# A change to a kernel

A Trainium2 kernel in raw Bass. Each change is traced through the code before it is run; then its result is given, and at the end why.

## The inputs

From the reference program:

~~~python
kernel_name = 'mk_gnn_preln_d4_gnn_r8_26c93a'
~~~

The reference program's inputs, by name, type and shape:

~~~text
x: float32 [6250, 128]
src: int32 [106250]
dst: int32 [106250]
edge_attr_128: float32 [106250, 128]
edge_attr_64: float32 [106250, 64]
L0_gnn_mW1: float32 [320, 128]
L0_gnn_mb1: float32 [128]
L0_gnn_mW2: float32 [128, 128]
L0_gnn_mb2: float32 [128]
L0_gnn_mW3: float32 [128, 128]
L0_gnn_mb3: float32 [128]
L0_gnn_uW1: float32 [256, 128]
L0_gnn_ub1: float32 [128]
L0_gnn_uW2: float32 [128, 128]
L0_gnn_ub2: float32 [128]
L0_gnn_gamma: float32 [128]
L0_gnn_beta: float32 [128]
L1_gnn_W: float32 [128, 128]
L1_gnn_b: float32 [128]
L2_gnn_lin_w: float32 [128, 128]
L2_gnn_lin_b: float32 [128]
L2_gnn_w1: float32 [128, 256]
L2_gnn_b1: float32 [256]
L2_gnn_w2: float32 [256, 128]
L2_gnn_b2: float32 [128]
L3_gnn_W1: float32 [128, 128]
L3_gnn_b1: float32 [128]
L3_gnn_W2: float32 [128, 128]
L3_gnn_b2: float32 [128]
~~~

## The kernel

This version passes the check below. Parts that the changes do not touch are left out, as marked.

~~~python
from contextlib import ExitStack
import concourse.bass as bass
from concourse import mybir
from concourse.alu_op_type import AluOpType as ALU
F32 = mybir.dt.float32
BF16 = mybir.dt.bfloat16
F16 = mybir.dt.float16
I32 = mybir.dt.int32
ACT = mybir.ActivationFunctionType
AX = mybir.AxisListType
RMAX = bass.bass_isa.ReduceOp.max
N = 6250
# ... lines 13 to 18 left out
LANES = 128
TG = 7
GE = TG * LANES
GROUPS = -(-E // GE)
TILES = GROUPS * TG
LAST = GROUPS - 1
LAST_E = E - LAST * GE
LAST_T = LAST_E // LANES
LAST_R = LAST_E % LANES
W = 64
CH = 7
NT = -(-N // LANES)
NP = NT * LANES
NCH = NT // CH
CN = CH * LANES
FULL_T = N // LANES
FIRST_SWEEP = 0
SWEEPS = NP // W
PAIRS = (GROUPS + 1) // 2
NPW = NP + W
TILE_LOW = (0, 4, 10, 16, 24, 30, 38)
TILE_END = (12, 20, 28, 38, 46, 54, 64)
TILE_D = [z - a for a, z in zip(TILE_LOW, TILE_END)]
# ... lines 42 to 48 stand in the diff
OUTSIDE = -3000.0
HB_BITS = 7
PADS_FROM = 96
PAD_SRC = NP - 1
PAD_DST = 30000
LN_EPS = 1e-5
class At:
    def __init__(self, c, b, t, known, u=None, r=None):
        self.c, self.b, self.t, self.known, self.u, self.r = c, b, t, known, u, r
    def had(self, n):
        return self.known is None or self.known >= n
    def has(self, n):
        return self.known is None or self.known + n < GROUPS
class Steps:
    def __init__(self, sem, **counts):
        self.sem, self.total, self.until = sem, 0, {}
        for step, count in counts.items():
            self.total += count
            self.until[step] = self.total
    def begin(self, n):
        return (n - 1) * self.total + 1
    def after(self, step, n):
        return (n - 1) * self.total + 1 + self.until[step]
class Chain:
    def __init__(self, eng, sem):
        self.eng, self.sem, self.n = eng, sem, 0
    def link(self, instruction):
        self.n += 1
        instruction.then_inc(self.sem, 1)
        self.eng.wait_ge(self.sem, self.n)
def gnn_kernel(nc, x, src_g, dst_g, src_rows, dst_rows, edge_attr_128, edge_attr_64_t,
# ... lines 80 to 82 left out
    with ctx:
# ... lines 84 to 91 left out
        table1 = dram("table1", (NP, F))
# ... lines 93 to 98 left out
        X = sb("X", [LANES, NT, F])
# ... lines 100 to 114 left out
        before = sb("before", [LANES, LANES], BF16)
# ... lines 116 to 150 left out
        ER, A1, A2, A3 = (tiled(i) for i in range(1, 5))
# ... lines 152 to 163 left out
        P2 = [POOLED[:, 8 * GE + i * 192:8 * GE + (i + 1) * 192].bitcast(BF16) for i in range(4)]
        P2_stage = POOLED[:, 0:GE * 3 // 2].bitcast(BF16).rearrange("p (t i f) -> p t i f", i=3, f=F)
        rest2 = pooled(4)[1]
        DIS = H[:, :, :].rearrange("p t f -> p (t f)")
        SE = R[1][:, 0:GE // 2].bitcast(BF16).rearrange("p (g e) -> p g e", g=TG)
        earlier = sb("earlier", [LANES, TG])
        to_spare = sb("to_spare", [LANES, TG])
        move = sb("move", [LANES, TG])
        left_rel = sb("left_rel", [LANES, TG])
        src_rows_g = GA[0][0:GROUPS, :, :].rearrange("p g f -> p (g f)").bitcast(I32)
        dst_rows_g = GA[1][0:GROUPS, :, :].rearrange("p g f -> p (g f)").bitcast(I32)
        src_f = pooled(2)[0][0:GROUPS, :]
        dst_f = pooled(2)[1][0:GROUPS, :]
        part_of = pooled(3)[0][:, 0:TILES].bitcast(I32)
        dst_t = pooled(3)[1][:, 0:TILES]
        was_left = pooled(4)[0][:, 0:TILES]
        is_left = pooled(4)[1][:, 0:TILES]
        LN = [{"six": sb(f"ln_six{i}", [LANES, CH, 6]), "mv": sb(f"ln_mv{i}", [LANES, CH, 2]),
               "var": sb(f"ln_var{i}", [LANES, CH]), "root": sb(f"ln_root{i}", [LANES, CH]),
               "scale": sb(f"ln_scale{i}", [LANES, CH]), "shift": sb(f"ln_shift{i}", [LANES, CH])} for i in range(4)]
        rows = A2
        out0 = [(GA[b], ER[b]) for b in range(2)]
# ... lines 186 to 191 stand in the diff
        PS = ctx.enter_context(nc.psum_tensor("PS", [F, 8 * 512], F32))
        def bank(i, rows, cols, at=0):
            return PS[0:rows, i * 512 + at:i * 512 + at + cols]
        def tiles(i, rows=LANES, inner=F):
            return bank(i, rows, TG * F).rearrange("p (g f) -> p g f", f=F)[:, :, 0:inner]
        def built(i, n):
            return PS[:, i * 512:(i + n) * 512].rearrange("p (s c) -> p s c", c=512)[:, :, 0:SUB * W].rearrange(
                "p s (h d) -> p s h d", d=W)
        IN_BANK = 512 // F
        PQ = bank(2, LANES, CH * 2 * F).rearrange("p (g f) -> p g f", f=2 * F)
        LOW_ROW, LOW_ALL = bank(6, 1, GROUPS), bank(6, LANES, GROUPS, 128)
        MOST = bank(6, 1, LANES, 256)
        AGG, AGG1 = bank(6, F, W), bank(5, F, W)
        HIST = bank(6, NT, LANES, 128)
        TURNED = [bank(6, LANES, NT, 256 + 64 * i) for i in range(1)]
        SCALE_ROW = bank(6, NT, LANES, 384)
        HISTT = bank(6, LANES, NT, W)
        IOTA = bank(7, LANES, W)
        KEYS = HALF_HI * max(TILE_D)
        IOTA_WORDS = bank(7, LANES, KEYS // 2, W).bitcast(I32)
        IOTA16 = bank(7, LANES, KEYS // 2, W).bitcast(F16)
        iota_long = R[0][:, 0:KEYS].bitcast(I32)
        iota16 = R[1][:, 0:KEYS // 2].bitcast(F16)
        WIN_NODE = bank(7, LANES, GROUPS, W + KEYS // 2)
        def sems(prefix, names):
            return {n: sem(f"{prefix}_{n}") for n in names.split()}
# ... lines 218 to 226 left out
        st = sems("st", "counted stored turned copied done")
        tables_stored, counts1_in, counts4_in = (slot_sems(n) for n in ("tables_stored", "counts1_in", "counts4_in"))
# ... lines 229 to 231 left out
        hs = sems("hs", "in done added")
        e0 = sems("e0", "idx onehot onehot_t x1_win x1 g1 x2 y2 g2 agg added")
        e1 = sems("e1", "idx onehot agg added")
        cb = sems("cb", "keyed built copied")
        count_turned, count_stored = slot_sems("count_turned"), slot_sems("count_stored")
        pair_in = slot_sems("pair_in", 4)
        d2 = sems("d2", "used done z tails")
        e3 = sems("e3", "idx onehot msg_in msg agg added")
        acc_done = [sem(f"acc_done{i}") for i in range(4)]
        gathered, attr_in, rows_in, window_in = (slot_sems(n) for n in ("gathered", "attr_in", "rows_in", "window_in"))
        PASS = ((GROUPS + 1) // 2, GROUPS // 2)
        SLOT_CHUNKS = ((NCH + 1) // 2, NCH // 2)
        x0 = Steps(sem("general0"), rel=1, masks=2, loaded=16 * 3 + 1, masks_t=1, x1=1, g1=1, x2=1, y2=1, g2=1,
                   agg=1, added=1)
        x1 = Steps(sem("general1"), rel=1, masks=2, loaded=1, agg=1, added=1)
        x2 = Steps(sem("general2"), loaded=16 * 2, rel=1, masks=2, first_of=2, earlier=1, move=1, idx=1, pick=1,
                   picked=1, rows=1, rows_out=1, sent=1)
        general_moved = sem("general_moved")
        x3 = Steps(sem("general3"), rel=1, masks=2, loaded=32 + 1, msg_in=1, msg=1, agg=1, added=1)
        LN_STEPS = "var root shift applied"
        ln, ln_c = sems("ln", LN_STEPS), sems("ln_c", LN_STEPS)
        def after_norms(phases, s, steps=ln, bufs=0):
            return {**s, "ln": steps, "before": phases * NCH, "bufs": bufs}
# ... lines 255 to 261 stand in the diff
        def first_weights():
            yield w_pq[:, 0:F], mW1[0:F, :]
            yield w_pq[:, F:2 * F], mW1[F:2 * F, :]
            for row, v in ((r_beta, beta), (r_ub2, ub2)):
                yield row[:, :], v.rearrange("(a f) -> a f", a=1).to_broadcast([LANES, F])
        def weights():
            for b in range(2):
                yield L[b][W:F, :], mW1[2 * F:2 * F + FE, :]
            yield w_m2[:, :], mW2
            yield w_m3[:, :], mW3
            yield w_uh[:, :], uW1[0:F, :]
            yield w_ua[:, :], uW1[F:2 * F, :]
            yield w_u2[:, :], uW2
            yield w_g[:, :], gW
            yield w_lin[:, :], lin_w
            yield w_z1[:, :], w1
            for h in range(2):
                yield w_z2[:, h, :], w2[h * F:(h + 1) * F, :]
            yield w_s1[:, :], sW1
            yield w_s2[:, :], sW2
            for col, v in ((c_mb1, mb1), (c_mb3, mb3), (c_ub1, ub1), (c_sb1, sb1)):
                yield col[:, :], v.rearrange("(p a) -> p a", a=1)
            for h in range(2):
# ... lines 285 to 291 left out
        def node_rows(t, k):
            return t[k * CN:(k + 1) * CN, :].rearrange("(t p) f -> p t f", p=LANES)
        def chunk(buf, k):
            return buf[:, k * CH:(k + 1) * CH, :]
        def tile_of(buf, k, j):
            return buf[:, k * CH + j, :]
# ... lines 298 to 307 left out
        def over_groups(eng, body):
# ... lines 309 to 311 left out
            with eng.Fori(1, last) as t:
# ... lines 313 to 316 left out
        def over_fours(eng, body):
# ... lines 318 to 320 left out
                        body(At(4 * u + r, r % 2, 2 * u + r // 2, None if known is None else known + r, u, r))
            four(0, 0)
            with eng.Fori(1, GROUPS // 4) as u:
                four(u, None)
            four(GROUPS // 4, GROUPS // 4 * 4)
        HALVES = ((0, SPLIT), (SPLIT, NT))
        HALF_CHUNKS = (range(0, SPLIT // CH), range(SPLIT // CH, NCH))
        def over_counts(eng, four):
            four(0, 0)
            with eng.Fori(1, PAIRS // 4) as u:
                four(u, None)
        def over_chunks(eng, *stages):
            most = max(lag for lag, _ in stages)
            for i in range(NCH + most):
                for lag, stage in stages:
                    k = i - lag
                    if 0 <= k < NCH:
                        stage(k, k % 2, lambda n, k=k: k >= n)
        def slot_count(k, per):
            return (k // 2 + 1) * 16 * per
        def part_from_waits(eng):
            eng.sem_inc(waits_passed, 1)
# ... lines 343 to 348 stand in the diff
            with eng.If(any_left > 0):
                with eng.Fori(FIRST_SWEEP, SWEEPS) as s:
                    with eng.Fori(0, LAST) as c:
                        body(s, c, (s - FIRST_SWEEP) * GROUPS + c + 1, None)
                    body(s, LAST, (s - FIRST_SWEEP) * GROUPS + LAST + 1, LAST)
                if steps:
                    eng.wait_ge(steps.sem, steps.begin((SWEEPS - FIRST_SWEEP) * GROUPS + 1))
        block = ctx.enter_context(nc.Block())
        @block.sync
        def _(sp):
            sp.wait_ge(pads_set, 3)
            for flat, to in ((dst_rows, dst_rows_g), (src_rows, src_rows_g)):
                sp.dma_start(to[0:LAST, :], flat[:, 0:LAST * GE].rearrange("a (c e) -> (a c) e", e=GE)
                             ).then_inc(idx_in, 16)
                sp.dma_start(to[LAST:GROUPS, 0:LAST_E], flat[:, LAST * GE:E]).then_inc(idx_in, 16)
            for k in range(NCH - 1):
                sp.dma_start(chunk(X, k), node_rows(x, k)).then_inc(x_in, 16)
            k = NCH - 1
            sp.dma_start(X[:, k * CH:FULL_T, :], x[k * CN:FULL_T * LANES, :].rearrange("(t p) f -> p t f", p=LANES)
                         ).then_inc(x_in, 16)
            sp.dma_start(X[0:N - FULL_T * LANES, FULL_T, :], x[FULL_T * LANES:N, :]).then_inc(x_in, 16)
            for to, frm in first_weights():
# ... lines 371 to 373 left out
            def nodes0(k, b, had):
                sp.wait_ge(n0["p_out"], k + 1)
                sp.wait_ge(n0["q_out"], k + 1)
                sp.dma_start(node_rows(src_table0, k), out0[b][0][:, :, :]).then_inc(tables_stored[b], 16)
                sp.dma_start(node_rows(dst_table0, k), out0[b][1][:, :, :]).then_inc(tables_stored[b], 16)
            over_chunks(sp, (0, nodes0))
# ... lines 380 to 385 left out
            def edges0(a):
                if a.had(2):
                    sp.wait_ge(e0["onehot_t"], a.c - 1)
                    sp.wait_ge(e0["x1_win"], a.c - 1)
                load0(a.c, a.b, a.known, rows_in[a.b], attr_in[a.b])
            over_groups(sp, edges0)
            def general0(s, c, n, known):
                sp.wait_ge(x0.sem, x0.after("masks", n))
                load0(c, 0, known, x0.sem, x0.sem)
            general_path(sp, general0, x0)
            sp.wait_ge(st["counted"], 1)
            for r in range(3):
                sp.dma_start(stats[r:r + 1, :].rearrange("a (h l) -> (a h) l", l=LANES), hist[:, r, :]
                             ).then_inc(st["stored"], 16)
            sp.wait_ge(st["stored"], 16 * 3)
            sp.wait_ge(e0["x1_win"], GROUPS)
            sp.wait_ge(e0["onehot_t"], GROUPS)
            def counts1(k, b, had):
                if had(2):
                    sp.wait_ge(n1a["agg"], k - 1)
                for i in range(2):
                    sp.dma_start(counts[b][i], stats[i:i + 1, k * CN:(k + 1) * CN].to_broadcast([F, CN])
# ... lines 408 to 415 stand in the diff
            def turn_counts(a):
                if a.r not in (1, 3) and a.known != LAST:
                    return
                slot, q = a.r // 2, 2 * a.u + a.r // 2
                sp.wait_ge(cb["copied"], len(PASSES) * (a.c + 1))
                part_from_waits(sp)
                if a.had(4):
                    sp.wait_ge(count_stored[slot], 16 * a.u)
                part_from_waits(sp)
                sp.dma_start_transpose(TURN[:, slot, :, :], COUNT[:, slot, :, :].rearrange("p h d -> p (h d)")
                                       ).then_inc(count_turned[slot], 16)
                sp.wait_ge(count_turned[slot], 16 * a.u + 16)
                part_from_waits(sp)
                sp.dma_start(edge_counts[bass.ds(q * LANES, LANES), :],
                             TURN[:, slot, :, :].rearrange("p h l -> p (h l)")).then_inc(count_stored[slot], 16)
            over_fours(sp, turn_counts)
            for slot in range(2):
                sp.wait_ge(count_stored[slot], 16 * (PAIRS // 2))
            def nodes2(k, b, had):
                sp.wait_ge(n2["out"], k + 1)
                sp.dma_start(node_rows(table2, k), table_stage[:, :, :]).then_inc(n2["stored"], 16)
                sp.dma_start(node_rows(sums, k), table_stage[:, :, :]).then_inc(n2["stored"], 16)
                sp.wait_ge(n2["low"], k + 1)
                sp.dma_start(parts2[k * CN:(k + 1) * CN, :].rearrange("(t p) f -> p t f", p=LANES),
                             P2_stage.rearrange("p t i f -> p t (i f)")).then_inc(n2["stored"], 16)
            over_chunks(sp, (0, nodes2))
            sp.wait_ge(scale_row, 1)
            sp.dma_start(stats[3:4, :].rearrange("a (h l) -> (a h) l", l=LANES), hist[:, 4, :]).then_inc(st["stored"], 16)
            sp.wait_ge(st["stored"], 16 * 4)
            sp.dma_start(DIS, stats[3:4, :].to_broadcast([F, NP])).then_inc(scale_in, 16)
            sp.wait_ge(n2["stored"], 48 * NCH)
# ... lines 447 to 454 left out
            def counts2(h):
# ... lines 456 to 466 left out
                for k in HALF_CHUNKS[h]:
                    if k >= 2:
                        sp.wait_ge(d2["tails"], k - 1)
                    sp.dma_start(GA[k % 2][:, :, :], node_rows(sums, k)).then_inc(sums_in[k % 2], 16)
            for h in range(2):
                counts2(h)
            sp.wait_ge(n3["mm"], NCH)
# ... lines 474 to 497 left out
            def result(k, b, had):
                sp.wait_ge(n4["out"], k + 1)
                if k < NCH - 1:
                    sp.dma_start(node_rows(out, k), chunk(X, k)).then_inc(n4["stored"], 16)
                else:
                    sp.dma_start(out[k * CN:FULL_T * LANES, :].rearrange("(t p) f -> p t f", p=LANES),
                                 X[:, k * CH:FULL_T, :]).then_inc(n4["stored"], 16)
                    sp.dma_start(out[FULL_T * LANES:N, :], X[0:N - FULL_T * LANES, FULL_T, :]
                                 ).then_inc(n4["stored"], 16)
            over_chunks(sp, (0, counts4), (4, result))
            sp.wait_ge(n4["stored"], 16 * (NCH + 1))
        @block.gpsimd
        def _(pool):
# ... lines 511 to 535 left out
            def add_row(k, row, done):
                pool.tensor_tensor(chunk(X, k), chunk(X, k), row[:, None, :].to_broadcast([LANES, CH, F]), ALU.add
# ... lines 538 to 553 left out
                pool.inc_swdge_sem([moved], [16 * TG], mode="sub")
            def gather_general(xs, table):
                def body(s, c, n, known):
                    pool.wait_ge(xs.sem, xs.after("masks", n))
                    part_from_waits(pool)
                    gather_group(0, table, general_moved)
                    all_landed(general_moved)
                    pool.sem_inc(xs.sem, 1)
                general_path(pool, body)
            def keep0(k, b, had):
                pool.wait_ge(ln["applied"], n0["before"] + k + 1)
                pool.tensor_tensor(chunk(H, k), rows[b][:, :, :], r_ub2[:, None, :].to_broadcast([LANES, CH, F]),
                                   ALU.add).then_inc(n0["kept"], 1)
            pool.wait_ge(first_in, N_FIRST)
            over_chunks(pool, (0, inverse_root(n0)), (1, keep0))
            tables_are_stored(pool)
            gather(e0["idx"], src_table0, e0["x1"])
            gather_general(x0, src_table0)
            pool.wait_ge(st["copied"], 1)
            pool.tensor_tensor(dinv1[:, :], dinv1[:, :], neg_half[:, :], ALU.pow).then_inc(st["done"], 1)
            def scaled1(k, b, had):
                pool.wait_ge(ln["applied"], n1b["before"] + k + 1)
# ... lines 576 to 582 stand in the diff
                pool.wait_ge(ln["applied"], n2["before"] + k + 1)
                add_row(k, r_b2, n2["b_added"])
            pool.wait_ge(hs["added"], 2 * GROUPS)
            pool.tensor_tensor(dinv2[:, :], degree2[:, :], neg_half[:, :], ALU.pow).then_inc(st["done"], 1)
            over_chunks(pool, (0, inverse_root(n2)), (1, bias2))
            pool.wait_ge(n2["acc_cp"], NCH)
            pool.wait_ge(n2["stored"], 48 * NCH)
            pool.wait_ge(zeroed, 32)
            def scatter_tile(b, g, done):
                pool.indirect_dma_start(
                    out=sums, out_offset=bass.IndirectOffsetOnAxis(ap=idx[b][:, g:g + 1], axis=0),
                    in_=A3[b][:, g, :], in_offset=None, compute_op=ALU.add).then_inc(done, 16)
            pool.sem_inc(x2.sem, 1)
            def scatter_general(s, c, n, known):
                pool.wait_ge(x2.sem, x2.after("rows_out", n))
                for g in range(TG):
                    part_from_waits(pool)
                    scatter_tile(0, g, general_moved)
                    pool.wait_ge(general_moved, 16)
                    pool.inc_swdge_sem([general_moved], [16], mode="sub")
                pool.sem_inc(x2.sem, 1)
            general_path(pool, scatter_general)
            pool.sem_inc(acc_done[2], 1)
            pool.memset(ACC[:, :], 0.0).then_inc(n3["acc_zero"], 1)
            def add_h(k, b, had):
                pool.wait_ge(ln["applied"], n3["before"] + k + 1)
                pool.tensor_tensor(chunk(X, k), chunk(X, k), table_stage[:, :, :], ALU.add).then_inc(n3["h_added"], 1)
            over_chunks(pool, (2, inverse_root(n3)), (4, add_h))
            pool.wait_ge(n3["stored"], 16 * NCH)
# ... lines 612 to 615 left out
            pool.wait_ge(n3["h_added"], NCH)
            over_chunks(pool, (0, bias4))
        @block.scalar
        def _(act):
            fn = nc.scalar.activation
            def normalize(s, frm, to, func, k, b):
                buf = LN[s["bufs"] + b]
                act.wait_ge(s["ln"]["shift"], s["before"] + k + 1)
                for j in range(CH):
                    last = fn(to(j), frm(j), func, scale=buf["scale"][:, j:j + 1], bias=buf["shift"][:, j:j + 1])
                last.then_inc(s["ln"]["applied"], 1)
            act.wait_ge(idx_in, 64)
            fn(dst_f, dst_rows_g, ACT.Copy).then_inc(as_float, 1)
            def turned0(k, b, had):
                act.wait_ge(n0["turn"], k + 1)
# ... lines 631 to 634 left out
            def apply0(k, b, had):
                if had(2):
                    act.wait_ge(n0["turn"], k - 1)
                    act.wait_ge(n0["kept"], k - 1)
                normalize(n0, lambda j: tile_of(X, k, j), lambda j: rows[b][:, j, :], ACT.Relu, k, b)
            def pq_out0(k, b, had):
                act.wait_ge(n0["mm"], k + 1)
                if had(2):
                    act.wait_ge(tables_stored[b], slot_count(k, 2) - 32)
                fn(out0[b][0][:, 0:IN_BANK, :], PQ[:, 0:IN_BANK, 0:F], ACT.Copy)
                fn(out0[b][1][:, 0:IN_BANK, :], PQ[:, 0:IN_BANK, F:2 * F], ACT.Copy).then_inc(n0["p_out"], 1)
            over_chunks(act, (0, apply0), (1, turned0), (2, pq_out0))
# ... lines 647 to 659 left out
            def edges0(a):
# ... lines 661 to 667 left out
                act.wait_ge(e0["y2"], c + 1)
                if a.had(2):
                    act.wait_ge(e0["agg"], c - 1)
                fn(A3[b][:, :, :], A2[b][:, :, :], ACT.Gelu_apprx_tanh).then_inc(e0["g2"], 1)
            over_groups(act, edges0)
            def general0(s, c, n, known):
                act.wait_ge(x0.sem, x0.after("masks", n))
                window(x0.sem, s * W, 0, dst_table0)
                act.wait_ge(x0.sem, x0.after("x1", n))
                fn(A1[0][:, :, :], tiles(0), ACT.Gelu_apprx_tanh, bias=c_mb1[:, :]).then_inc(x0.sem, 1)
                act.wait_ge(x0.sem, x0.after("y2", n))
                fn(A3[0][:, :, :], A2[0][:, :, :], ACT.Gelu_apprx_tanh).then_inc(x0.sem, 1)
            general_path(act, general0)
            act.wait_ge(st["turned"], 1)
            fn(dinv1[:, :], TURNED[0], ACT.Copy).then_inc(st["copied"], 1)
            def act1(k, b, had):
                act.wait_ge(n1a["mm2"], k + 1)
                if had(1):
                    act.wait_ge(n1a["mm3"], k)
                fn(t_stage[:, :, :], tiles(2), ACT.Gelu_apprx_tanh, bias=c_ub1[:, :]).then_inc(n1a["act"], 1)
            def apply1(k, b, had):
                if had(2):
# ... lines 690 to 703 stand in the diff
                    act.wait_ge(cb["built"], len(PASSES) * a.c + i + 1)
                    if i == 0 and a.r % 2 == 0 and a.had(4):
                        act.wait_ge(count_turned[slot], 16 * a.u)
                    fn(COUNT[:, slot, SUB * subs[0]:SUB * (subs[-1] + 1), half:half + W]
                       .rearrange("p (s h) d -> p s h d", h=SUB),
                       built(PASS_BANKS[i][0], len(subs)), ACT.Copy).then_inc(cb["copied"], 1)
            over_fours(act, copy_counts)
            act.wait_ge(acc_done[1], 1)
            def acc_copy2(k, b, had):
                if had(2):
                    act.wait_ge(n2["mm"], k - 1)
                fn(acc_stage[b][:, :, :], chunk_t(ACC, k), ACT.Copy).then_inc(n2["acc_cp"], 1)
            def apply2(k, b, had):
                if had(2):
                    act.wait_ge(n2["turn"], k - 1)
                normalize(n2, lambda j: tile_of(X, k, j), lambda j: rows[b][:, j, :], ACT.Relu, k, b)
            def turned2(k, b, had):
                act.wait_ge(n2["turn"], k + 1)
                if had(2):
                    act.wait_ge(n2["mm2"], k - 1)
                fn(A1[b][:, :, :], tiles(2), ACT.Copy).then_inc(n2["turned"], 1)
            def part2(i, frm, after, done):
                def stage(k, b, had):
                    act.wait_ge(n2[after], k + 1)
                    if i == 0 and had(1):
                        act.wait_ge(n2["stored"], 48 * k)
# ... lines 730 to 732 left out
            over_chunks(act, (0, acc_copy2), (3, apply2), (3, turned2), (4, part2(0, table_stage[:, :, :], "out", "high")),
                        (4, part2(1, rest, "r1", "mid")), (4, part2(2, rest, "r2", "low")))
            def general2(s, c, n, known):
# ... lines 736 to 740 left out
                fn(A3[0][:, :, :], tiles(4), ACT.Copy).then_inc(x2.sem, 1)
# ... lines 742 to 757 left out
            def hidden3(k, b, had):
# ... lines 759 to 761 left out
                for h in range(2):
                    fn(hid_stage[h][:, :, :], tiles(2 + 2 * h), ACT.Relu, bias=c_b1[:, h:h + 1]
                       ).then_inc(n3["act"], 1)
            def apply3(k, b, had):
                if had(1):
                    act.wait_ge(n3["stored"], 16 * k)
                    act.wait_ge(n3["turn2"], k)
                    act.wait_ge(n3["h_added"], k)
                normalize(n3, lambda j: tile_of(X, k, j), lambda j: table_stage[:, j, :], ACT.Relu, k, b)
# ... lines 771 to 773 left out
            def table3_out(k, b, had):
                act.wait_ge(ln["applied"], n3["before"] + k + 1)
                act.dma_start(node_rows(table3, k), table_stage[:, :, :]).then_inc(n3["stored"], 16)
            over_chunks(act, (3, apply3), (0, hidden3), (3, table3_out), (3, ht3))
            def edges3(a):
# ... lines 779 to 782 left out
                fn(A3[b][:, :, :], A2[b][:, :, :], ACT.Silu).then_inc(e3["msg"], 1)
            over_groups(act, edges3)
            def general3(s, c, n, known):
                act.wait_ge(x3.sem, x3.after("msg_in", n))
                fn(A3[0][:, :, :], A2[0][:, :, :], ACT.Silu).then_inc(x3.sem, 1)
# ... lines 788 to 793 left out
            over_chunks(act, (0, act4))
        @block.vector
        def _(dve):
# ... lines 797 to 811 left out
            def scale_shift(s, times=None):
                def stage(k, b, had):
                    buf, steps, n = LN[s["bufs"] + b], s["ln"], s["before"] + k
                    dve.wait_ge(steps["root"], n + 1)
                    if had(2):
                        dve.wait_ge(steps["applied"], n - 1)
                    if times is None:
                        ch.link(v.tensor_copy(buf["scale"][:, :], buf["root"][:, :]))
                    else:
                        ch.link(v.tensor_tensor(buf["scale"][:, :], buf["root"][:, :], times[:, k * CH:(k + 1) * CH],
                                                ALU.mult))
                    v.scalar_tensor_tensor(buf["shift"][:, :], buf["mv"][:, :, 0], -1.0, buf["scale"][:, :],
                                           ALU.mult, ALU.mult).then_inc(steps["shift"], 1)
                return stage
# ... lines 826 to 882 left out
            v.memset(X[PADS_FROM:LANES, FULL_T, :], 0.0).then_inc(pads_set, 1)
            dve.wait_ge(idx_in, 64)
            ch.link(v.tensor_reduce(low_g[:, :], dst_rows_g, AX.X, ALU.min))
# ... lines 886 to 923 left out
            ch.link(v.tensor_reduce(left_most[:, :], is_left, AX.X, ALU.max))
# ... lines 925 to 946 left out
            ch.link(v.tensor_reduce(left_max[:, :], MOST, AX.X, ALU.max))
            v.tensor_scalar(leftI[:, :], left_max[:, :], 0.0, None, ALU.is_gt).then_inc(left_ready, 1)
            dve.wait_ge(x_in, 16 * (NCH + 1))
            def statistics0(k, b, had):
                statistics(n0, lambda j: tile_of(X, k, j), k, b, had)
            def tail0(k, b, had):
# ... lines 953 to 955 left out
                if had(2):
                    dve.wait_ge(tables_stored[b], slot_count(k, 2) - 32)
                v.tensor_copy(out0[b][0][:, IN_BANK:CH, :], PQ[:, IN_BANK:CH, 0:F])
                v.tensor_copy(out0[b][1][:, IN_BANK:CH, :], PQ[:, IN_BANK:CH, F:2 * F]).then_inc(n0["q_out"], 1)
            over_chunks(dve, (1, scale_shift(n0)), (0, statistics0), (3, tail0))
# ... lines 961 to 968 left out
            dve.wait_ge(n0["kept"], NCH)
            for b in range(2):
                source_indices(e0["idx"], b, b)
            v.tensor_tensor(X[:, :, :], X[:, :, :], r_beta[:, None, :].to_broadcast([LANES, NT, F]), ALU.add
# ... lines 973 to 1017 left out
            finish_edges(0, e0, x0, general0)
            def agg1(k, b, had):
                dve.wait_ge(counts1_in[b], slot_count(k, 2))
                dve.wait_ge(n1a["mm"], k + 1)
                if had(1):
                    dve.wait_ge(n1a["mm2"], k)
                cnt, inv = (c.rearrange("p (t n) -> p t n", n=LANES) for c in counts[b])
                agg = agg_stage[:, :, :]
                v.scalar_tensor_tensor(agg, cnt, c_mb3[:, :], tiles(0), ALU.mult, ALU.add).then_inc(n1a["agg1"], 1)
                dve.wait_ge(n1a["agg1"], k + 1)
                v.tensor_tensor(agg, agg, inv, ALU.mult).then_inc(n1a["agg"], 1)
            def residual1(k, b, had):
                dve.wait_ge(n1a["mm3"], k + 1)
                v.tensor_tensor(chunk(H, k), chunk(H, k), tiles(4), ALU.add).then_inc(n1a["y"], 1)
            def statistics1(k, b, had):
                dve.wait_ge(n1a["y"], k + 1)
                statistics(n1b, lambda j: tile_of(H, k, j), k, b, had)
            def x1_sum(k, b, had):
                dve.wait_ge(n1b["scaled"], k + 1)
                v.tensor_tensor(chunk(X, k), chunk(X, k), rows[b][:, :, :], ALU.add).then_inc(n1b["x"], 1)
                dve.wait_ge(n1b["x"], k + 1)
                statistics(n1c, lambda j: tile_of(X, k, j), k, b, had)
            def scale_table1(k, b, had):
# ... lines 1041 to 1048 stand in the diff
            def keyed(c, b, later):
                if later:
                    dve.wait_ge(cb["built"], len(PASSES) * (c - 1))
                one_hot16(HHI[b][:, :, :], of_group16("src_hi", c), NT + 1)
                one_hot16(HLO[b][:, :, :], of_group16("src_lo", c), LANES)
                for g in range(TG):
                    for name, first, n in (("key", 0, HALF_HI), ("key_late", HALF_HI, NT - HALF_HI)):
                        at, n = TILE_AT[g] + first * TILE_D[g], n * TILE_D[g]
                        shape = [LANES, n // 2, 2]
                        last = v.tensor_tensor(
                            KEYED[b][:, at:at + n].rearrange("p (w two) -> p w two", two=2),
                            IOTA16[:, 0:n].rearrange("p (w two) -> p w two", two=2),
                            parts[name][:, bass.ds(c * TG + g, 1), :].to_broadcast(shape), ALU.is_equal)
                last.then_inc(cb["keyed"], 1)
            for b in range(2):
                window_one_hot(e1, OH, b, b, None, False)
                keyed(b, b, False)
            def add_degrees(c):
                dve.wait_ge(hs["done"], GROUPS + c + 1)
                dve.wait_ge(hs["added"], GROUPS + c)
                v.tensor_tensor(degree2[:, :], degree2[:, :], HISTT, ALU.add).then_inc(hs["added"], 1)
            def edges1(a):
                b, c, other = a.b, a.c, 1 - a.b
# ... lines 1072 to 1088 left out
            def x2_sum(k, b, had):
                dve.wait_ge(n2["mm"], k + 1)
                if had(1):
                    dve.wait_ge(n2["x"], k)
                for j in range(CH):
                    last = v.scalar_tensor_tensor(val_stage[:, j, :], tiles(0)[:, j, :],
                                                  dinv1[:, k * CH + j:k * CH + j + 1], r_gb[:, :], ALU.mult, ALU.add)
                last.then_inc(n2["v"], 1)
                dve.wait_ge(n2["v"], k + 1)
                v.scalar_tensor_tensor(chunk(X, k), val_stage[:, :, :], 0.0, chunk(X, k), ALU.max, ALU.add
                                       ).then_inc(n2["x"], 1)
                dve.wait_ge(n2["x"], k + 1)
                statistics(n2, lambda j: tile_of(X, k, j), k, b, had)
            def table2_rows(k, b, had):
                dve.wait_ge(n2["mm2"], k + 1)
                dve.wait_ge(st["done"], 2)
                if had(1):
                    dve.wait_ge(n2["stored"], 48 * k)
                v.tensor_tensor(table_stage[:, :, :], tiles(4), chunk_cols(dinv2, k), ALU.mult
                                ).then_inc(n2["out"], 1)
            rest = rest2.rearrange("p (t f) -> p t f", f=F)
            def rest_of(i, frm, after, done):
                def stage(k, b, had):
# ... lines 1112 to 1118 stand in the diff
            v.tensor_copy(hist[:, 4, :], SCALE_ROW).then_inc(scale_row, 1)
            def sum_rows(done, c, b):
                v.tensor_tensor(SE, SM, before[:, None, :].to_broadcast([LANES, TG, LANES]), ALU.mult
                                ).then_inc(done("first_of")[0], 1)
                v.tensor_scalar(to_spare[:, :], of_group(srcI, c), -1.0, spare_row[:, :], ALU.mult, ALU.add
                                ).then_inc(done("first_of")[0], 1)
                dve.wait_ge(*done("first_of"))
                v.tensor_reduce(earlier[:, :], SE, AX.X, ALU.add).then_inc(done("earlier")[0], 1)
                dve.wait_ge(*done("earlier"))
                v.scalar_tensor_tensor(move[:, :], earlier[:, :], 0.0, to_spare[:, :], ALU.is_gt, ALU.mult
                                       ).then_inc(done("move")[0], 1)
                dve.wait_ge(*done("move"))
            def sum_indices(ready, c, b):
                v.tensor_tensor(idx[b][:, :], of_group(srcI, c), move[:, :], ALU.add).then_inc(ready, 1)
            def general2(s, c, n, known):
                if known == LAST:
                    v.memset(SR[0][:, LAST_E:GE], PAD_SRC)
                general_masks(x2, OHB[:, :, :], s, c, n)
                v.tensor_tensor(SM, SR[0].rearrange("p (g e) -> p g e", g=TG),
                                of_group(srcI, c)[:, :, None].to_broadcast([LANES, TG, LANES]), ALU.is_equal
                                ).then_inc(x2.sem, 1)
                dve.wait_ge(x2.sem, x2.after("masks", n))
# ... lines 1141 to 1150 left out
            def x3_sum(k, b, had):
                dve.wait_ge(n3["mm2"], k + 1)
                v.tensor_tensor(chunk(X, k), chunk(X, k), tiles(0), ALU.add).then_inc(n3["x"], 1)
                dve.wait_ge(n3["x"], k + 1)
                statistics(n3, lambda j: tile_of(X, k, j), k, b, had)
            dve.wait_ge(n2["b_added"], NCH)
            over_chunks(dve, (3, scale_shift(n3)), (2, x3_sum))
            dve.wait_ge(n3["acc_zero"], 1)
            dve.wait_ge(n3["ht"], NCH)
# ... lines 1160 to 1194 left out
            def x4_sum(k, b, had):
                dve.wait_ge(n4["mm2"], k + 1)
                dve.wait_ge(n4["b_added"], k + 1)
                v.tensor_tensor(chunk(X, k), chunk(X, k), tiles(2), ALU.add).then_inc(n4["out"], 1)
            dve.wait_ge(n3["ht"], NCH)
            dve.wait_ge(n3["h_added"], NCH)
            over_chunks(dve, (0, hh4), (2, x4_sum))
        @block.tensor
        def _(pe):
# ... lines 1204 to 1220 left out
            def turn(i, stage):
                for j in range(TG):
                    last = mm(tiles(i)[:, j, :], stage[:, j, :], ident[:, :], start=True, stop=True)
                return last
# ... lines 1225 to 1258 left out
            def turn0(k, b, had):
# ... lines 1260 to 1262 left out
                turn(0, rows[b]).then_inc(n0["turn"], 1)
# ... lines 1264 to 1271 left out
            over_chunks(pe, (0, turn0), (1, tables0))
            pe.wait_ge(loads, N_LOADS)
            pe.wait_ge(n0["q_out"], NCH)
            pe.wait_ge(n0["p_out"], NCH)
# ... lines 1276 to 1294 left out
            def edges0(a):
# ... lines 1296 to 1304 left out
                if a.had(1):
                    pe.wait_ge(e0["g2"], c)
                    pe.wait_ge(hs["added"], c + 1)
                    group_aggregate(e0, c - 1, 1 - b, A3[1 - b], a.had(2))
            over_groups(pe, edges0)
            pe.wait_ge(e0["g2"], GROUPS)
            group_aggregate(e0, LAST, LAST % 2, A3[LAST % 2], True)
            def general0(s, c, n, known):
# ... lines 1313 to 1318 left out
                aggregate(A3[0], 0).then_inc(x0.sem, 1)
            general_path(pe, general0)
            pe.wait_ge(st["counted"], 1)
            pe.wait_ge(acc_done[0], 1)
            mm(TURNED[0], hist[:, 3, :], ident[0:NT, 0:NT], start=True, stop=True).then_inc(st["turned"], 1)
            pe.wait_ge(acc_done[0], 1)
            def messages1(k, b, had):
                if had(1):
                    pe.wait_ge(n1a["agg"], k)
                wide(0, w_m3[:, :], chunk_t(ACC, k), True, True).then_inc(n1a["mm"], 1)
            def update1(k, b, had):
                if had(1):
                    pe.wait_ge(n1a["act"], k)
                if had(LAG_TURN1):
                    pe.wait_ge(n1c["acc"], k - LAG_TURN1 + 1)
                wide(2, w_uh[:, :], chunk_t(HT, k), True, False)
                pe.wait_ge(n1a["agg"], k + 1)
                wide(2, w_ua[:, :], agg_stage[:, :, :], False, True).then_inc(n1a["mm2"], 1)
            def output1(k, b, had):
                pe.wait_ge(n1a["act"], k + 1)
                if had(1):
                    pe.wait_ge(n1a["y"], k)
                per_tile(4, t_stage, w_u2[:, :]).then_inc(n1a["mm3"], 1)
            def turn1(k, b, had):
# ... lines 1343 to 1349 stand in the diff
                pe.wait_ge(cb["keyed"], c + 1)
                if later:
                    pe.wait_ge(cb["copied"], len(PASSES) * c)
                for i, (subs, banks) in enumerate(zip(PASSES, PASS_BANKS)):
                    if i == len(PASSES) - 1:
                        count_sources(c, b)
                        pe.wait_ge(cb["copied"], len(PASSES) * c + 1)
                    for g in range(TG):
                        d = TILE_D[g]
                        for sub, at in zip(subs, banks):
                            moving = KEYED[b][:, TILE_AT[g] + sub * SUB * d:TILE_AT[g] + (sub + 1) * SUB * d]
                            last = mm(built(at, 1)[:, 0, :, TILE_LOW[g]:TILE_END[g]], HLO[b][:, g, :],
                                      moving.rearrange("p (h d) -> p h d", d=d), start=g == 0, stop=g == TG - 1,
                                      skip_group_check=True)
                    last.then_inc(cb["built"], 1)
            def count_sources(c, b):
                pe.wait_ge(hs["added"], GROUPS + c)
                for g in range(TG):
                    last = mm(HISTT, HLO[b][:, g, :], HHI[b][:, g, 0:NT], start=g == 0, stop=g == TG - 1)
                last.then_inc(hs["done"], 1)
            def aggregate1(c, b, t, later):
                pe.wait_ge(gathered[b], 16 * TG * (PASS[b] + t))
# ... lines 1372 to 1387 left out
            def turn2(k, b, had):
# ... lines 1389 to 1391 left out
                turn(2, rows[b]).then_inc(n2["turn"], 1)
# ... lines 1393 to 1398 left out
            over_chunks(pe, (0, product2), (2, turn2), (2, linear2))
# ... lines 1400 to 1452 left out
            pe.wait_ge(d2["z"], NCH)
# ... lines 1454 to 1470 left out
            def turn_table3(k, b, had):
# ... lines 1472 to 1474 left out
                turn(6, table_stage).then_inc(n3["turn2"], 1)
            over_chunks(pe, (1, output3), (0, free3), (0, hidden3), (3, turn_table3))
            pe.wait_ge(n3["ht"], NCH)
            def edges3(a):
                pe.wait_ge(e3["msg"], a.c + 1)
                group_aggregate(e3, a.c, a.b, A3[a.b], a.had(1))
            over_groups(pe, edges3)
            def general3(s, c, n, known):
                pe.wait_ge(x3.sem, x3.after("msg", n))
                aggregate(A3[0], 0).then_inc(x3.sem, 1)
# ... lines 1485 to 1495 left out
            over_chunks(pe, (0, hidden4), (1, output4))
# ... lines 1497 to 1522 left out
~~~

## The check

Each version is built for the chip and then run in the instruction-level simulator with its race detector on. The run must end, and the outputs must be finite and agree with the reference within bounds. A version can fail by a data race, a semaphore race, a deadlock, NaN or inf, wrong values, a read of memory that it has not written, or a refusal by the build. The simulator fills memory that was never written with NaN and refuses most reads of bytes that still belong to an earlier tile.

## Change 1, to the kernel above

~~~diff
--- before.py
+++ after.py
@@ -42,7 +42,7 @@
 TILE_AT = [NT * sum(TILE_D[:g]) for g in range(TG + 1)]
 HALF_HI = (NT + 1) // 2
 SUB = 7
-LAG_TURN1 = 5
+LAG_TURN1 = 7
 PASSES = ((0, 1, 2), (3, 4), (5, 6))
 PASS_BANKS = ((0, 1, 2), (3, 4), (0, 1))
 SPLIT = 4 * CH
@@ -186,6 +186,7 @@
         val_stage = A3[0]
         acc_stage = ER
         table_stage = sb("table_stage", [LANES, CH, F])
+        table_stage1 = [table_stage, A3[1]]
         t_stage, agg_stage = A1[0], A1[1]
         hid_stage = A3
         counts = [(R[b][:, :], ERf[b][:, :]) for b in range(2)]
@@ -255,7 +256,7 @@
         n0 = after_norms(0, sems("n0", "kept turn turned ht mm p_out q_out"))
         n1a = sems("n1a", "mm agg1 agg mm2 act mm3 y")
         n1b = after_norms(1, sems("n1b", "scaled x"))
-        n1c = after_norms(0, sems("n1c", "turn acc stored"), ln_c, 2)
+        n1c = after_norms(0, sems("n1c", "turn acc"), ln_c, 2)
         n2 = after_norms(2, sems("n2", "acc_cp b_added mm v x turn turned mm2 out high r1 mid r2 low stored"))
         n3 = after_norms(3, sems("n3", "mm act mm2 x h_added stored turn2 ht acc_zero"))
         n4 = sems("n4", "b_added hh1 hh mm act mm2 out stored")
@@ -343,6 +344,9 @@
         def tables_are_stored(eng):
             for b in range(2):
                 eng.wait_ge(tables_stored[b], 32 * SLOT_CHUNKS[b])
+        def table1_is_stored(eng):
+            for b in range(2):
+                eng.wait_ge(tables_stored[b], 48 * SLOT_CHUNKS[b])
         def general_path(eng, body, steps=None):
             eng.wait_ge(left_ready, 1)
             any_left = eng.value_load(leftI[0:1, 0:1], min_val=0, max_val=1)
@@ -408,8 +412,8 @@
                                  ).then_inc(counts1_in[b], 16)
             def table1_out(k, b, had):
                 sp.wait_ge(ln_c["applied"], k + 1)
-                sp.dma_start(node_rows(table1, k), table_stage[:, :, :]).then_inc(n1c["stored"], 16)
-            over_chunks(sp, (0, counts1), (6, table1_out))
+                sp.dma_start(node_rows(table1, k), table_stage1[b][:, :, :]).then_inc(tables_stored[b], 16)
+            over_chunks(sp, (0, counts1), (7, table1_out))
             sp.dma_start(sums[NP:NP + LANES, :], zeros[:, :]).then_inc(zeroed, 16)
             sp.dma_start(parts2[NP:NPW, :].rearrange("n (i f) -> n i f", f=F),
                          zeros[0:W, :].bitcast(BF16)[:, None, 0:F].to_broadcast([W, 3, F])).then_inc(zeroed, 16)
@@ -576,7 +580,7 @@
                 pool.tensor_tensor(rows[b][:, :, :], rows[b][:, :, :], r_gamma[:, None, :].to_broadcast([LANES, CH, F]),
                                    ALU.mult).then_inc(n1b["scaled"], 1)
             over_chunks(pool, (0, inverse_root(n1b)), (1, scaled1), (2, inverse_root(n1c)))
-            pool.wait_ge(n1c["stored"], 16 * NCH)
+            table1_is_stored(pool)
             gather(e1["idx"], table1, e1["agg"])
             gather_general(x1, table1)
             def bias2(k, b, had):
@@ -690,14 +694,14 @@
                     act.wait_ge(n1b["x"], k - 1)
                 normalize(n1b, lambda j: tile_of(H, k, j), lambda j: rows[b][:, j, :], ACT.Identity, k, b)
             def apply_table1(k, b, had):
-                if had(1):
-                    act.wait_ge(n1c["turn"], k)
-                    act.wait_ge(n1c["stored"], 16 * k)
-                normalize(n1c, lambda j: tile_of(X, k, j), lambda j: table_stage[:, j, :], ACT.Relu, k, b)
+                if had(2):
+                    act.wait_ge(n1c["turn"], k - 1)
+                    act.wait_ge(tables_stored[b], 32 * SLOT_CHUNKS[b] + 16 * (k // 2))
+                normalize(n1c, lambda j: tile_of(X, k, j), lambda j: table_stage1[b][:, j, :], ACT.Relu, k, b)
             def self_loop1(k, b, had):
                 act.wait_ge(n1c["turn"], k + 1)
                 fn(chunk_t(ACC, k), tiles(2), ACT.Copy).then_inc(n1c["acc"], 1)
-            over_chunks(act, (1, act1), (2, apply1), (4, apply_table1), (5, self_loop1))
+            over_chunks(act, (8, self_loop1), (1, act1), (3, apply1), (6, apply_table1))
             def copy_counts(a):
                 slot, half = a.r // 2, (a.r % 2) * W
                 for i, subs in enumerate(PASSES):
@@ -1041,8 +1045,8 @@
                 dve.wait_ge(st["done"], 1)
                 scale_shift(n1c, dinv1)(k, b, had)
             dve.wait_ge(beta_added, 1)
-            over_chunks(dve, (0, agg1), (1, residual1), (2, scale_shift(n1b)), (1, statistics1), (4, scale_table1),
-                        (3, x1_sum))
+            over_chunks(dve, (0, agg1), (1, residual1), (2, scale_shift(n1b)), (1, statistics1), (5, scale_table1),
+                        (4, x1_sum))
             dve.wait_ge(n1c["acc"], NCH)
             for b in range(2):
                 source_indices(e1["idx"], b, b)
@@ -1112,7 +1116,7 @@
                     dve.wait_ge(n2[after], k + 1)
                     v.tensor_tensor(rest, frm, P2_stage[:, :, i, :], ALU.subtract).then_inc(n2[done], 1)
                 return stage
-            dve.wait_ge(n1c["stored"], 16 * NCH)
+            table1_is_stored(dve)
             over_chunks(dve, (4, rest_of(0, table_stage[:, :, :], "high", "r1")), (4, rest_of(1, rest, "mid", "r2")),
                         (3, table2_rows), (1, scale_shift(n2)), (0, x2_sum))
             dve.wait_ge(turned_scale, 1)
@@ -1343,7 +1347,7 @@
                 pe.wait_ge(ln_c["applied"], k + 1)
                 if had(1):
                     pe.wait_ge(n1c["acc"], k)
-                turn(2, table_stage).then_inc(n1c["turn"], 1)
+                turn(2, table_stage1[b]).then_inc(n1c["turn"], 1)
             over_chunks(pe, (0, messages1), (1, update1), (1, output1), (LAG_TURN1, turn1))
             pe.wait_ge(n1c["acc"], NCH)
             def build(c, b, later):
~~~

### Trace

1. The diff, hunk by hunk.
- `LAG_TURN1` goes 5 to 7.
- `table_stage1 = [table_stage, A3[1]]` is new.
- `n1c` loses its `stored` semaphore.
- `table1_is_stored` waits for `48 * SLOT_CHUNKS[b]` on both `tables_stored`.
- SP stores table1 from slot b, increments `tables_stored[b]`, and moves to lag 7.
- Pool and DVE replace their `n1c["stored"]` waits.
- ACT's `apply_table1` alternates slots. ACT's stages become self_loop1 at 8 (first in the list), act1 at 1, apply1 at 3, apply_table1 at 6.
- DVE's scale_table1 goes 4 to 5 and x1_sum 3 to 4.
- PE's `turn1` reads `table_stage1[b]`.

2. Sizes. N = 6250 gives NT = 49, NCH = 7 and SLOT_CHUNKS = (4, 3). `PS` has F partitions and is sliced to LANES rows, and the node chunks fit F = 128. So `tiles(2)` spans banks 2 and 3. Both stages are [128, 7, 128] fp32. Nothing is allocated, since A3[1] already exists.

3. Semaphore counts. The layer-0 stores add 32 per chunk, so slot 0 stands at 128 and slot 1 at 96. Table1 adds 16 per chunk, ending at 192 and 144, which is 48*4 and 48*3. `apply_table1` at k=2 waits slot 0 for 128+16 (chunk 0 stored). At k=3 it waits slot 1 for 96+16, and at k=6 slot 0 for 128+48 (chunks 0, 2, 4).

4. Can two stores in one slot fill each other's count? SP issues chunk k after `ln_c["applied"]` reaches k+1. ACT gives that only after its wait for chunk k-2's store. So at most one table1 store per slot is in flight, as ACT's waits for one chunk's store need: the Trainium skill's DMA page says that only the full count means the data landed. Layer-0 increments finished earlier, because Pool's gathers follow `tables_are_stored` and layer 1 follows the edge pass. No ambiguous wait appears.

5. Slot reuse. ACT rewrites slot b at chunk k after `n1c["turn"] >= k-1`, so PE has read chunk k-2. The store wait covers SP's read. First use at k=0 and 1 has no such wait. A3[1] was last read by PE in `group_aggregate` of the edge pass. PE waits `acc_done[0]` before messages1, and apply_table1(1) depends through agg, y, x and shift on PE's `mm`. That orders the first overwrite.

6. PSUM banks 2 and 3. PE trip i runs messages1(i), update1(i-1), output1(i-1), turn1(i-7). `had(7)` in update1 is never true for k up to 6. Could update1 overwrite an unread turn? turn1(0) comes at trip 7, after update1(6) and output1(6). Could turn1(0) overwrite banks that act1(6) still reads? output1(6) waits `n1a["act"] >= 7` just before it on PE. Later turns wait `acc >= k`. Both hazards are ordered.

7. Deadlock, ACT against PE. ACT trip 6 does act1(5), apply1(3), apply_table1(0). Trip 7 does act1(6), apply1(4), apply_table1(1). Trip 8 does self_loop1(0), apply1(5), apply_table1(2). self_loop1(0) needs turn1(0), which needs `applied >= 1` (trip 6), act1(6) (trip 7), and residual1(5) for output1(6) (DVE trip 6). apply_table1(2) needs that same turn1(0) and chunk 0's store. Trip 9 takes turn1(1), needing applied 2 and acc 1, both past. At the end, trip 12 runs self_loop1(4) then apply_table1(6) with turn at least 5. Trips 13 and 14 drain self loops 5 and 6.

8. Deadlock through DVE and Pool. DVE trip i runs agg1(i), residual1(i-1), scale_shift(i-2), statistics1(i-1), scale_table1(i-5), x1_sum(i-4). x1_sum(k) at trip k+4 needs scaled1(k), so apply1(k) at ACT trip k+3. That needs scale_shift(k) at DVE trip k+2 and x1_sum(k-2), also at k+2. For k=6, ACT trip 9 follows apply_table1(2), which needs scale_table1(2) at DVE trip 7, before trip 10. scale_table1(k) at k+5 waits applied k-1, which is apply_table1(k-2) at ACT trip k+4. For k=4, trip 9 waits for ACT trip 8, whose needs end by DVE trip 7. Pool's inverse_root(n1c)(k) at trip k+2 follows scaled1(k+1), so apply1(k+1) at ACT k+4. That needs scale_shift(k+1) at DVE k+3 and precedes DVE's k+5. No cycle.

9. SP. counts1 runs trips 0 to 6 and table1_out trips 7 to 13. counts1(6) waits agg 5, met on DVE trip 4. The first store then needs applied 1. ACT first needs a store at trip 8. This also closes.

10. LN buffers and rows. x1_sum and scale_table1 shift together, so statistics of chunk k still follow scale_table1(k-2) on DVE. `rows[b]` is protected by `n1b["x"] >= k-1`. PE reads neither.

11. After the phase: can something overwrite A3[1] while chunk 5's store still reads it? `acc >= 7` proves the turns and, through apply_table1(6), chunk 4's store. It does not prove chunk 5's. DVE passes `n1c["acc"]` and then writes idx, OH, `HHI`, `HLO` and `KEYED`, with no store wait. KEYED needs 49*142 = 6958 halfwords per slot, so 6958 words for both, against 8*GE = 7168 words. The placement of KEYED, HHI and HLO is left out. A3[1] is `pooled(4)[1]`, at 9*GE upward if the pool is packed as `P2` shows. A KEYED pair packed from the bottom ends below 8*GE. No printed line puts a pass-1 buffer on A3[1].

12. Printed later writers of that region. `rest` is `pooled(4)[1]` and is written in the n2 loops after `table1_is_stored(dve)`. val_stage is A3[0]. table_stage is rewritten by table2_rows after the same wait. Pool gathers table1 after both full counts. These reads and writes are closed.

13. Weighing. Counts, slots, banks and queue orders all close on printed lines. The riskiest new access is chunk 5's store out of A3[1] after `acc` reaches 7. Its printed overwriter, `rest`, is closed by `table1_is_stored(dve)`. What remains is a possible race with a hidden alias of KEYED, HHI or HLO. The forecast is a pass, held with moderate confidence.

Verdict before the run: it passes the check (chance of passing: 62 in 100).

### Result

The version passed the check.

## Why change 1 passed

A near version failed with a semaphore race:

~~~text
SemaphoreRace: Activation (I-2338) waits for semaphore $220 n1c_stored >= 16, which can be met by SP (I-252) (incremented it to 16) and also by SP (I-254) (incremented it to 32): on hardware the wait may pass after either.
~~~

From that version to this one:

~~~diff
--- before.py
+++ after.py
@@ -257,5 +257,5 @@
         n1a = sems("n1a", "mm agg1 agg mm2 act mm3 y")
         n1b = after_norms(1, sems("n1b", "scaled x"))
-        n1c = after_norms(0, sems("n1c", "turn acc stored"), ln_c, 2)
+        n1c = after_norms(0, sems("n1c", "turn acc"), ln_c, 2)
         n2 = after_norms(2, sems("n2", "acc_cp b_added mm v x turn turned mm2 out high r1 mid r2 low stored"))
         n3 = after_norms(3, sems("n3", "mm act mm2 x h_added stored turn2 ht acc_zero"))
@@ -345,4 +345,7 @@
             for b in range(2):
                 eng.wait_ge(tables_stored[b], 32 * SLOT_CHUNKS[b])
+        def table1_is_stored(eng):
+            for b in range(2):
+                eng.wait_ge(tables_stored[b], 48 * SLOT_CHUNKS[b])
         def general_path(eng, body, steps=None):
             eng.wait_ge(left_ready, 1)
@@ -410,5 +413,5 @@
             def table1_out(k, b, had):
                 sp.wait_ge(ln_c["applied"], k + 1)
-                sp.dma_start(node_rows(table1, k), table_stage1[b][:, :, :]).then_inc(n1c["stored"], 16)
+                sp.dma_start(node_rows(table1, k), table_stage1[b][:, :, :]).then_inc(tables_stored[b], 16)
             over_chunks(sp, (0, counts1), (7, table1_out))
             sp.dma_start(sums[NP:NP + LANES, :], zeros[:, :]).then_inc(zeroed, 16)
@@ -578,5 +581,5 @@
                                    ALU.mult).then_inc(n1b["scaled"], 1)
             over_chunks(pool, (0, inverse_root(n1b)), (1, scaled1), (2, inverse_root(n1c)))
-            pool.wait_ge(n1c["stored"], 16 * NCH)
+            table1_is_stored(pool)
             gather(e1["idx"], table1, e1["agg"])
             gather_general(x1, table1)
@@ -694,5 +697,5 @@
                 if had(2):
                     act.wait_ge(n1c["turn"], k - 1)
-                    act.wait_ge(n1c["stored"], 16 * (k - 1))
+                    act.wait_ge(tables_stored[b], 32 * SLOT_CHUNKS[b] + 16 * (k // 2))
                 normalize(n1c, lambda j: tile_of(X, k, j), lambda j: table_stage1[b][:, j, :], ACT.Relu, k, b)
             def self_loop1(k, b, had):
@@ -1114,5 +1117,5 @@
                     v.tensor_tensor(rest, frm, P2_stage[:, :, i, :], ALU.subtract).then_inc(n2[done], 1)
                 return stage
-            dve.wait_ge(n1c["stored"], 16 * NCH)
+            table1_is_stored(dve)
             over_chunks(dve, (4, rest_of(0, table_stage[:, :, :], "high", "r1")), (4, rest_of(1, rest, "mid", "r2")),
                         (3, table2_rows), (1, scale_shift(n2)), (0, x2_sum))
~~~

The easiest place to break is the store count once two table1 stores may be in flight.

In the near version both stages were stored under `n1c["stored"]`, and ACT at k=2 waited for `16 * (k - 1)` = 16. By then only `ln_c["applied"]` gates SP, so the stores of chunks 0 and 1 can both be outstanding. The message names that wait, with SP's increments to 16 (I-252) and to 32 (I-254), likely those two stores.

The Trainium skill's DMA page gives the rule. A transfer's engines post their increments separately, so two transfers sharing a semaphore can fill each other's count. ACT could then overwrite slot 0 while chunk 0 is still being read.

Here SP increments `tables_stored[b]`, and ACT waits for `32 * SLOT_CHUNKS[b] + 16 * (k // 2)`. Slot 0 starts at 128 and slot 1 at 96. Chunk 2 needs 144 on slot 0, and chunk 3 needs 112 on slot 1. SP cannot issue chunk k until `applied` reaches k+1, which follows the wait for chunk k-2, so each semaphore has at most one table1 store outstanding. The final `48 * SLOT_CHUNKS[b]` gives 192 and 144, the exact totals.

On a chip. No chip run of this version is shown, and a pass in the simulator leaves that open.

The trace in hindsight. The forecast was right. Steps 3 and 4 decided it: the bases 128 and 96, the totals 192 and 144, and one outstanding table1 store per slot all recount correctly.

Step 11 is false in "49*142 = 6958 halfwords per slot". The entries of `TILE_D` are 12, 16, 18, 22, 22, 24, 26 and sum to 140, so a slot has 6860 halfwords and both have 6860 words. That is still below 7168, so its conclusion stands.

Step 11 also rests on left-out lines for the placement of `KEYED`, `HHI`, `HLO` and `A3[1]`. The simulator pass settles, for the checker, the doubt about an alias racing with chunk 5's store, and the deadlock doubts of steps 7 to 9.

To carry over. When one staging buffer becomes two, their DMA stores may overlap and a wait counts only the earlier one, check that each slot has its own semaphore and that the producer's slot wait keeps one store per semaphore in flight. If a semaphore is reused, recount its base from the earlier phase for each slot.
